# A change to a kernel

A Trainium2 kernel in raw Bass. Each change is traced through the code before it is run; then its result is given, and at the end why.

## The inputs

From the reference program:

~~~python
kernel_name = 'mk_adaln_d1_jaxref_r4_8db7de'
~~~

The reference program's inputs, by name, type and shape:

~~~text
L0_attn_in_features: float32 [8, 512, 256]
L0_attn_q_proj_weight: float32 [256, 256]
L0_attn_k_proj_weight: float32 [256, 256]
L0_attn_v_proj_weight: float32 [256, 256]
L0_attn_o_proj_weight: float32 [256, 256]
L0_ffn_ln_g: float32 [256]
L0_ffn_ln_b: float32 [256]
L0_ffn_wq: float32 [256, 256]
L0_ffn_wk: float32 [256, 256]
L0_ffn_wv: float32 [256, 256]
L0_ffn_wo: float32 [256, 256]
L0_ffn_gate_w: float32 [8, 256]
L0_ffn_w1: float32 [8, 256, 1024]
L0_ffn_b1: float32 [8, 1024]
L0_ffn_w2: float32 [8, 1024, 256]
L0_ffn_b2: float32 [8, 256]
L0_c: float32 [8, 256]
L0_wmod: float32 [256, 1536]
~~~

## The kernel

This version passes the check below. Parts that the changes do not touch are left out, as marked.

~~~python
from contextlib import ExitStack
import numpy as np
import concourse.bass as bass
from concourse import mybir
F32 = mybir.dt.float32
BF16 = mybir.dt.bfloat16
I32 = mybir.dt.int32
ALU = mybir.AluOpType
ACT = mybir.ActivationFunctionType
AX_X = mybir.AxisListType.X
P = 128
# ... lines 12 to 18 stand in the diff
WIDTH = (16, 8)
CAUSAL = (True, False)
M_PARTS = 3
SLICES = 8
# ... lines 23 to 25 left out
BLANK_SLICES = ((3, 7), (6, 7))
TILES = 2
TILE_ROWS = 64
PASSES = (2, 1)
MAX_ROW = 61
ONES_DMAS = 18
UNIT_HEADS = 8
GROUP = 4
BATCHES = 8
LOOPS = BATCHES - 2
UNITS = ((0, 1), (2, 3, 4, 5))
T_STEPS = 4
VALUES_SLOT = (3, 1)
# ... lines 39 to 45 stand in the diff
    first = head_at(k) * TILES // GROUP * TILE_ROWS
    return slice(first, first + TILE_ROWS)
# ... lines 48 to 54 stand in the diff
def attention(main, lead, beside, handed=(), hand_on=None):
    out, waiting = [], {}
    for at, item in handed:
        waiting.setdefault(at, []).append(item)
    count = max(len(main), len(lead))
    early = set()
    for p in range(count):
        for half in (range(2), range(2, SLOTS)):
# ... lines 63 to 71 left out
            for k in half:
                for item in beside.pop(p * SLOTS + k, []):
                    if item[0] == "maxima_early":
                        if p + 1 < len(lead):
                            early.add(item[1])
                            out.append(("maxima", *lead[p + 1], item[1]))
                    elif item[0] == "values_early":
                        early.add("values")
# ... lines 80 to 89 stand in the diff
                waiting.setdefault((p + NORMALISE_AFTER, TURN_SLOT), []).append(("normalise", off, a, s // T_STEPS))
        if p < len(lead) and lead[p][2] % GROUP == GROUP - 1:
            waiting.setdefault((p + ROWS_AFTER, TURN_SLOT), []).append(("max_rows", lead[p][0], lead[p][1], lead[p][2] // GROUP))
    for p, k in sorted(waiting):
        if hand_on is None:
            out += waiting[p, k]
        else:
            hand_on += [((p - count, k), (i[0], i[1] - 1, *i[2:])) for i in waiting[p, k]]
    for slot in sorted(beside):
        assert slot >= count * SLOTS
        out += [item for item in beside[slot] if not item[0].endswith("_early")]
    return out
# ... lines 102 to 110 stand in the diff
    return [("layernorm", off, n, piece) for piece in range(LN_PIECES)]
def place_layernorm(plan, at, off, n, together=1):
    for piece, item in enumerate(layernorm_items(off, n)):
        place(plan, at + piece // together, [item])
# ... lines 115 to 131 stand in the diff
        for n in range(2, 4):
            items += [*in_pieces("expert_in", off, j, n), ("gelu", off, j, n)]
# ... lines 134 to 167 stand in the diff
    before += attention([], steps_of_attention(0, 1)[:LEAD], {}, hand_on=first)
    first = sorted((at, (i[0], i[1] + 1, *i[2:])) for at, i in first)
# ... lines 170 to 195 stand in the diff
    left = []
    loop = attention(steps_of_attention(0, 1) + steps_of_attention(2, 0), ahead, beside, first, left)
# ... lines 198 to 214 stand in the diff
    place_experts(beside, 0, n1 + 15)
    place(beside, n1 + 48, [("load_gate", 1), ("load_expert_in", 1, 0), ("load_expert_out", 1, 0)])
    place(beside, n1 + 56, [("bias_part", 1, 0), ("bias_columns", 1)])
    place_experts(beside, 1, 2 * n1 + 3)
    ahead = steps_of_attention(0, 1)[LEAD:] + steps_of_attention(1, 1)
    after = attention(steps_of_attention(0, 1) + steps_of_attention(1, 1), ahead, beside, first)
    after = [item for item in after if item != ("keep_x", 2)]
# ... lines 222 to 235 left out
BANKS = ("scores0", "scores1", "scores2", "max0", "max1", "max2", "out", "side")
# ... lines 237 to 239 left out
    for name, items in plan:
        count = dict.fromkeys(BANKS, 0)
        unfinished = set()
        assert len(set(items)) == len(items)
        for item in items:
# ... lines 245 to 259 left out
        for bank in BANKS:
            begun[bank] += turns * count[bank]
    return fills, per_loop
def build(nc, x, wq1, wk1, wv1, wo1, ln_g, ln_b, wq2, wk2, wv2, wo2, w1, b1, w2, b2, c, wmod, out):
    _, S, D = x.shape
    E, _, F = w1.shape
    T = S // P
    C = D // P
    FT = F // P
    EXP_TOK = S // 2
    assert S == 512 and D == 256 and T == 4 and C == 2 and EXP_TOK == 256
    plan = sections()
    fills, per_loop = number_fills(plan)
    q_dram = [nc.dram_tensor("q_parts0", (2, SLICES, D, S), BF16, kind="Internal").ap(),
              nc.dram_tensor("q_parts1", (2, C, SLICES, P, S), BF16, kind="Internal").ap()]
    k_dram = [nc.dram_tensor("k_parts0", (2, SLICES, D, S), BF16, kind="Internal").ap(),
              nc.dram_tensor("k_parts1", (2, C, SLICES, P, S), BF16, kind="Internal").ap()]
    mod_dram = nc.dram_tensor("mod_rows", (BATCHES, 4 * D), F32, kind="Internal").ap()
    with ExitStack() as ctx:
        def sb(name, shape, dt=F32):
            return ctx.enter_context(nc.sbuf_tensor(name, shape, dt))
# ... lines 281 to 284 left out
        region = {b: psum("bank_" + b, [P, 512])[:, :] for b in BANKS}
        outb, side = region["out"], region["side"]
        ident = sb("ident", [P, P])
        causal = sb("causal", [P, S])
# ... lines 289 to 293 left out
        w_qkv = [[sb("w%s%d" % (n, a), [P, C, D]) for n in "qkv"] for a in range(2)]
        w_o = [sb("wo%d" % a, [P, C, D]) for a in range(2)]
# ... lines 296 to 298 left out
        x_in = sb("x_in", [P, T, D])
        x_again = sb("x_again", [P, T, D])
        x1 = sb("x1", [P, T, D])
        x_res = sb("x_res", [P, T, D])
        normed = [sb("normed%d" % n, [P, T, D]) for n in range(2)]
        ffn_x = normed[1]
        ffn_xT_next = sb("ffn_xT_next", [P, C, S])
        ffn_xT = sb("ffn_xT", [P, C, S])
        act_T = sb("act_T", [P, C, S])
        parts = [sb("parts%s" % n, [P, 3, C, S], BF16) for n in "qk"]
        rest = sb("rest", [P, 2, S])
# ... lines 310 to 316 left out
        heads_T = sb("heads_T", [P, C, S])
# ... lines 318 to 320 left out
        mod_bc = sb("mod_bc", [P, 3, D])
# ... lines 322 to 330 left out
        mean_var = sb("mean_var", [P, 3, T, 2])
        rstd = sb("rstd", [P, 3, T])
# ... lines 333 to 338 stand in the diff
        gate_tmp = hidden_T[0:BATCHES, 4:8, :].rearrange("b (k i) d -> b k i d", k=2)
        def stage(tile, at, shape):
            n = shape[0] * shape[1]
            flat_tile = tile[:, :, :].rearrange("p a s -> p (a s)")[:, at:at + n]
# ... lines 343 to 348 left out
        filled = {b: sem("filled_" + b) for b in BANKS}
        drained = {b: sem("drained_" + b) for b in BANKS}
# ... lines 351 to 373 left out
        rstd_made = [sem("rstd_made%d" % n) for n in range(3)]
        normed_made = [sem("normed_made%d" % n) for n in range(3)]
        top_made = [sem("top_made%d" % a) for a in range(2)]
        second_made = [sem("second_made%d" % a) for a in range(2)]
        split_made = [sem("split_made%d" % a) for a in range(2)]
# ... lines 379 to 385 left out
        x1_made = sem("x1_made")
# ... lines 387 to 395 left out
        def number(fill):
            return fill[1]
        def wait(eng, semaphore, value):
            if value > 0:
                eng.wait_ge(semaphore, value)
        def filled_by(name, item):
            return fills[name, item] if (name, item) in fills else fills[name, (*item, 0)]
        def walk(eng, share, in_pieces=False, start=False):
            for name, items in plan:
                if (name == "start") != start:
                    continue
                if not in_pieces:
                    items = [i[:-1] if i[0] in PIECES else i for i in items
                             if i[0] not in PIECES or i[-1] == PIECES[i[0]] - 1]
                for turn in range(LOOPS if name == "loop" else 1):
                    for item in items:
                        if item[0] in share:
                            fs = [(bank, turn * per_loop[bank] + n) for bank, n in filled_by(name, item)]
                            share[item[0]](item[1] + turn + (LOOPS if name == "after" else 0), fs, *item[2:])
# ... lines 415 to 443 left out
        def _(sp):
            for j in range(2):
                sp.sem_inc(y_stored[j], 1)
            sp.sem_inc(y_made, 1)
            def load_x(b, f):
# ... lines 449 to 455 stand in the diff
                sp.dma_start(mod_bc[:, :, :].rearrange("p v d -> p (v d)"),
                             mod_dram[b, 0:3 * D].partition_broadcast(P)).then_inc(mod_loaded, 16)
            def load_gate(b, f):
                wait(sp, y_made, 2 * b + 1)
                sp.dma_start(gb_bc[:, :], mod_dram[b, 3 * D:4 * D].partition_broadcast(P)).then_inc(gate_loaded, 16)
# ... lines 461 to 463 left out
            def expert_in(b, f, j, n):
                hidden_fill[0] = f[0]
            def load_expert_in(b, f, j):
# ... lines 467 to 469 left out
                else:
                    bank, _ = hidden_fill[0]
                    wait(sp, filled[bank], number(hidden_fill[0]) + 1)
                sp.dma_start(w_in[:, :, :], w1[e].rearrange("(c p) n -> p c n", p=P)).then_inc(w_in_loaded, 16)
            def load_expert_out(b, f, j):
# ... lines 475 to 483 stand in the diff
                for at, (part, n, again) in zip(FIRST_SLICES[a], (Q_COPIES, K_COPIES)[t], strict=True):
                    src = parts[t][:, part:part + 1, oc, :].broadcast_to([P, n, S]) if again else parts[t][:, part:part + n, oc, :]
                    sp.dma_start(dst[:, at:at + n, :], src).then_inc(parts_stored[a], 16)
            def stacks(b, f, u):
                a = 0 if u in UNITS[0] else 1
                d = WIDTH[a]
                buf = buffer_of(u, b)
                wait(sp, parts_stored[a], 16 * copies * (b + 1))
                wait(sp, *buffer_free(u, b))
                at = u % 2 * UNIT_HEADS
# ... lines 494 to 559 left out
        def _(pool):
# ... lines 561 to 567 left out
                               pattern=[[-1, P]], channel_multiplier=1).then_inc(const_made, 1)
            pool.affine_select(out=causal[:, S - P:S], in_=causal[:, S - P:S], compare_op=ALU.is_ge, fill=MASKED,
# ... lines 570 to 586 stand in the diff
                n = 4 * groups * b + 4 * g
                buf = g % 2
                wait(pool, drained["side"], number(f[0]) + 1)
# ... lines 590 to 592 left out
                else:
                    other, count = previous(a, b)
# ... lines 595 to 604 left out
            def scores(b, f, a, s, k):
                if not CAUSAL[a] or k < GROUP - 1:
                    return
                bank, _ = f[0]
# ... lines 609 to 613 left out
            def ffn_input(b, f, half):
                for t in range(2 * half, 2 * half + 2):
                    wait(pool, normed_made[1], T * b + t + 1)
                    pool.tensor_tensor(ffn_x[:, t, :], normed[1][:, t, :], mod_bc[:, 1, :], ALU.mult).then_inc(ffn_scaled, 1)
# ... lines 618 to 629 stand in the diff
                (bank, _), = f
                wait(pool, res_made, T * (b + 1))
                wait(pool, drained[bank], number(f[0]) + 1)
                pool.tensor_tensor(y_out[:, j, :, :], y_out[:, j, :, :], x_res[:, 2 * j:2 * j + 2, :], ALU.add)\
                    .then_inc(y_made, 1)
            def bias_part(b, f, piece):
# ... lines 636 to 666 stand in the diff
                    return
                (bank, _), = f
                wait(act, filled[bank], number(f[0]) + 1)
                if n == 1:
                    nc.scalar.activation(ffn_xT_next[:, cc, :], region[bank], ACT.Copy).then_inc(drained[bank], 1)
                else:
                    nc.scalar.activation(act_T[:, cc, :], region[bank], ACT.Identity, bias=lnb_T[:, cc:cc + 1],
                                         scale=lng_T[:, cc:cc + 1]).then_inc(drained[bank], 1)
            def scores(b, f, a, s, k):
                q0 = (s % T) * P if CAUSAL[a] else 0
                if k == 0:
                    if s >= 2:
                        wait(act, values_done[a], steps_of[a] * b + s - 1)
                    else:
                        other, count = previous(a, b)
                        wait(act, values_done[other], steps_of[other] * count - 1 + s)
                bank, _ = f[0]
# ... lines 684 to 692 stand in the diff
                groups = [h // GROUP for h in HEADS]
                if g >= 2:
                    wait(act, sums_inverted[a], groups[a] * b + g - 1)
                else:
                    other, count = previous(a, b)
                    wait(act, sums_inverted[other], groups[other] * count)
                nc.scalar.activation(out_raw[:, g % 2, :], outb[:, :], ACT.Copy).then_inc(drained["out"], 1)
            def head_features(b, f, a, cc):
                (bank, _), = f
                wait(act, filled[bank], number(f[0]) + 1)
                nc.scalar.activation(heads_T[:, cc, :], region[bank], ACT.Copy).then_inc(drained[bank], 1)
# ... lines 704 to 709 stand in the diff
                if n == 0:
# ... lines 711 to 713 left out
                for k in range(2):
                    ins = nc.scalar.activation(hidden_T[:, 2 * n + k, :], region[bank][:, k * 256:(k + 1) * 256],
                                               ACT.Gelu, bias=b1_cur[:, j, 2 * n + k:2 * n + k + 1])
                ins.then_inc(drained[bank], 1)
            def keep_v(b, f):
                wait(act, values_done[1], steps_of[1] * b)
                nc.scalar.activation(v_tile[1][:, :, :, 0:WIDTH[1]], v_next[:, :, :, :], ACT.Copy).then_inc(v_kept, 1)
            def ffn_sum(b, f, mc):
                sum_fill[0] = f[0]
            sum_fill = {}
            def keep_x(b, f):
                if sum_fill:
                    bank, _ = sum_fill[0]
# ... lines 727 to 734 stand in the diff
            for k in range(4):
                pe.matmul(outb[:, k * P:(k + 1) * P], zeros[:, :], zeros[:, :], start=True, stop=True)
            maxb = (region["max0"], region["max1"])
            pe.wait_ge(weights_in, 16 * 9)
            n = 0
            for i in range(4):
                for ic in range(C):
                    if n >= 2:
                        pe.wait_ge(pro_drained, n - 1)
                    for oc in range(C):
                        ins = pe.transpose(maxb[n % 2][:, oc * P:(oc + 1) * P], stage_w[i][:, oc, ic * P:(ic + 1) * P],
# ... lines 746 to 767 left out
            def start_fill(f):
                bank, _ = f
                wait(pe, drained[bank], number(f))
            def to_features(b, f, n, cc):
                (bank, _), = f
                start_fill(f[0])
                if n == 1:
                    wait(pe, ffn_x_made, T * (b + 1))
                    src = ffn_x
                else:
                    wait(pe, normed_made[n], T * (b + 1))
                    src = normed[n % 2]
                for t in range(T):
                    ins = pe.transpose(region[bank][:, t * P:(t + 1) * P], src[:, t, cc * P:(cc + 1) * P], ident[:, :])
                ins.then_inc(filled[bank], 1)
            def wait_drained(fs, into=None):
                for bank, n in {bank: (bank, n) for bank, n in sorted(fs)}.values():
                    if bank != into:
                        wait(pe, drained[bank], number((bank, n)) + 1)
            features_fill, scores_fill = {}, {}
# ... lines 788 to 815 stand in the diff
                u = unit_of(a, g * GROUP)
                buf = buffer_of(u, b)
                if g * GROUP % UNIT_HEADS == 0 and qt == 0 and k == 0:
                    wait(pe, stack_loaded[u], 16 * stack_dmas[u] * (b + 1))
                bank, _ = f[0]
# ... lines 821 to 861 left out
            def values(b, f, a, s):
                g, kt = s // T, s % T
                q0 = kt * P if CAUSAL[a] else 0
                if kt == 0:
                    start_fill(f[0])
                    if a == 1 and s == 0:
                        wait(pe, v_kept, b + 1)
                bank, _ = scores_fill[s % 2]
                wait(pe, drained[bank], number(scores_fill[s % 2]) + 1)
                if CAUSAL[a]:
                    wait(pe, masked_made, T * HEADS[a] // GROUP * b + s + 1)
                for k in range(GROUP):
                    ins = pe.matmul(outb[32 * k:32 * k + WIDTH[a] + 1, q0:S], v_tile[a][:, kt, g * GROUP + k, :],
                                    probs[s % 2][:, k, q0:S], start=(kt == 0), stop=(kt == T - 1),
                                    skip_group_check=True)
                ins.then_inc(values_done[a], 1)
# ... lines 878 to 889 left out
            def head_features(b, f, a, cc):
# ... lines 891 to 894 left out
                for t in range(T):
                    ins = pe.transpose(region[bank][:, t * P:(t + 1) * P], heads[:, t, cc * P:(cc + 1) * P], ident[:, :])
                ins.then_inc(filled[bank], 1)
                heads_fill[cc] = f[0]
            heads_fill = {}
            turned_fill = {}
# ... lines 901 to 916 stand in the diff
                    wait_drained(heads_fill.values(), bank)
                    start_fill(f[0])
                ins = pe.matmul(region[bank], w_o[1][:, cc, mc * P:(mc + 1) * P], heads_T[:, cc, :],
# ... lines 920 to 925 left out
            def expert_in(b, f, j, n, k):
# ... lines 927 to 941 left out
            def expert_out(b, f, j, k, part):
# ... lines 943 to 948 left out
                for ft in range(2 * part, 2 * part + 2):
                    ins = pe.matmul(region[bank][:, 0:D], hidden_T[:, ft, k * P:(k + 1) * P],
# ... lines 951 to 953 left out
            walk(pe, {"to_features": to_features_noted, "qk": qk, "v": v, "maxima": maxima,
                      "max_rows": max_rows, "scores": scores, "values": values, "normalise": normalise_noted,
                      "head_features": head_features, "attention_out": attention_out, "ffn_sum": ffn_sum,
                      "expert_in": expert_in, "expert_out": expert_out}, in_pieces=True)
        @block.vector
# ... lines 959 to 989 stand in the diff
                    for t in range(2 * piece, 2 * piece + 2):
                        v.bn_stats(stats[:, n, t, :], src[:, t, :]).then_inc(stats_made[n], 1)
                elif piece == 2:
# ... lines 993 to 1009 stand in the diff
                (bank, _), = f
                if cc == 0:
                    v.tensor_copy(mod_cur[:, :], mod_T[:, :, b:b + 1].rearrange("p k b -> p (k b)"))\
                        .then_inc(mod_cur_made, 1)
                wait(dve, filled[bank], number(f[0]) + 1)
                if cc == 0:
# ... lines 1016 to 1031 stand in the diff
                bank, _ = f[0]
                wait(dve, filled[bank], number(f[0]) + 1)
                at = head_at(k) * T + qt
                dst = neg_max[:, g % 2, at:at + 1]
# ... lines 1036 to 1051 left out
            def normalise(b, f, a, g):
# ... lines 1053 to 1057 left out
                v.reciprocal(inv, turned[:, :, :, d]).then_inc(sums_inverted[a], 1)
                wait(dve, sums_inverted[a], groups * b + g + 1)
# ... lines 1060 to 1074 stand in the diff
                for j in range(2):
                    v.tensor_copy(b1_cur[:, j, :], b1_T[:, (b * 2 + j) % E * FT:((b * 2 + j) % E + 1) * FT]).then_inc(b1_made, 1)
            def ffn_sum(b, f, mc):
# ... lines 1078 to 1081 left out
            def expert_out(b, f, j, k):
# ... lines 1083 to 1142 left out
def kernel(**inputs):
# ... lines 1144 to 1147 left out
    for name in _INS:
        a = np.ascontiguousarray(inputs[name])
        arrays[f"in_{name}_dram"] = a
        args.append(nc.dram_tensor(f"in_{name}_dram", a.shape, mybir.dt.from_np(a.dtype), kind="ExternalInput").ap())
# ... lines 1152 to 1157 left out
~~~

## The check

Each version is built for the chip and then run in the instruction-level simulator with its race detector on. The run must end, and the outputs must be finite and agree with the reference within bounds. A version can fail by a data race, a semaphore race, a deadlock, NaN or inf, wrong values, a read of memory that it has not written, or a refusal by the build. The simulator fills memory that was never written with NaN and refuses most reads of bytes that still belong to an earlier tile.

## Change 1, to the kernel above

~~~diff
--- before.py
+++ after.py
@@ -12,7 +12,8 @@
 LN_EPS = 1e-5
 GATE_MIN = 0.25
 NEWTON = 3
-ROOT_STEPS = 3 + 3 * NEWTON
+GUESS_STEPS = 3
+ROOT_STEPS = GUESS_STEPS + 1 + 4 * NEWTON
 MASKED = -1e30
 LEAD = 8
 HEADS = (16, 32)
@@ -39,7 +40,8 @@
 ROWS_AFTER = 2
 NORMALISE_AFTER = 3
 TURN_SLOT = 1
-LN_PIECES = 5 + ROOT_STEPS
+NEWTON_PIECE = 3 + GUESS_STEPS
+LN_PIECES = NEWTON_PIECE + 3
 def head_at(k):
     return k // 2 + k % 2 * (GROUP // 2)
 def tile_rows(k):
@@ -48,7 +50,7 @@
 def column_of(a, g, i, k):
     per = GROUP // TILES
     return (g % (UNIT_HEADS // GROUP) * PASSES[a] + i) * per + head_at(k) % per
-PIECES = {"qk": 2, "v": 2, "attention_out": 2, "ffn_sum": 2, "expert_in": 2, "expert_out": 4}
+PIECES = {"ffn_sum": 2, "expert_in": 2, "expert_out": 4}
 SLOTS = GROUP
 def in_pieces(*item):
     return [(*item, part) for part in range(PIECES[item[0]])]
@@ -80,10 +82,16 @@
                         out.append(("values", *main[p]))
                     else:
                         out.append(item)
-        if p < len(main) and "values" in early:
-            early.discard("values")
-        elif p < len(main):
-            waiting.setdefault((p + 1, VALUES_SLOT[main[p][1]]), []).append(("values", *main[p]))
+        if p < len(main):
+            off, a, s = main[p]
+            at = (p + 1, VALUES_SLOT[a])
+            if "values" in early:
+                early.discard("values")
+            else:
+                waiting.setdefault(at, []).append(("values", *main[p]))
+            if s % T_STEPS == T_STEPS - 1:
+                half = p * 2 + 2 + VALUES_SLOT[a] // 2 + 1
+                waiting.setdefault((half // 2, half % 2 * 2 + 1), []).append(("sums_out", *main[p]))
         if p < len(main):
             off, a, s = main[p]
             if s % T_STEPS == T_STEPS - 1:
@@ -102,9 +110,9 @@
 def place(plan, at, items, every=1):
     for n, item in enumerate(items):
         plan.setdefault(at + n * every, []).append(item)
-def place_together(plan, ats, items):
+def place_at(plan, ats, items):
     for at, item in zip(ats, items, strict=True):
-        plan.setdefault(at, []).extend(in_pieces(*item))
+        plan.setdefault(at, []).extend(in_pieces(*item) if item[0] in PIECES else [item])
 def steps_of_attention(off, a):
     return [(off, a, s) for s in range(T_STEPS * HEADS[a] // GROUP)]
 def layernorm_items(off, n):
@@ -115,17 +123,18 @@
 def features_items(off, n):
     return [("to_features", off, n, c) for c in range(2)]
 def v_items(a, off):
-    return [("v", off, a, half) for half in range(2)]
+    return [("v", off, a, t) for t in range(T_STEPS)]
 def qk_items(a, off):
-    return [("qk", off, a, t, oc) for t in range(2) for oc in range(2)]
+    return [("qk", off, a, t, oc, half) for t in range(2) for oc in range(2) for half in range(2)]
 def out_items(off):
-    return [("attention_out", off, half) for half in range(2)]
+    return [("attention_out", off, t) for t in range(T_STEPS)]
 def place_experts(plan, off, at):
     place(plan, at, [("head_features", off, 1, 0), ("head_features", off, 1, 1)], SLOTS)
-    place_together(plan, (at + 2 * SLOTS, at + 3 * SLOTS), [("ffn_sum", off, 0), ("ffn_sum", off, 1)])
+    place_at(plan, (at + 2 * SLOTS, at + 3 * SLOTS), [("ffn_sum", off, 0), ("ffn_sum", off, 1)])
     place(plan, at + 3 * SLOTS, [("keep_x", off + 1)])
     for j, start in ((0, at + 4 * SLOTS), (1, at + 8 * SLOTS)):
         items = plan.setdefault(start, [])
+        items.append(("gelu_table", off, j))
         for n in range(2):
             items += [*in_pieces("expert_in", off, j, n), ("gelu", off, j, n)]
         items += [("values_early",), ("maxima_early", 0), ("maxima_early", 1)]
@@ -134,34 +143,32 @@
         items += [("maxima_early", 2), ("maxima_early", 3)]
         if j == 0:
             items.append(("load_expert_in", off, 1))
-        place_together(plan, (start + SLOTS, start + 2 * SLOTS), [("expert_out", off, j, k) for k in range(2)])
+        place_at(plan, (start + 2, start + 2 * SLOTS), [("expert_out", off, j, k) for k in range(2)])
         if j == 0:
             plan[start + 2 * SLOTS].append(("load_expert_out", off, 1))
 def sections():
     start = [("load_x", 0), *layernorm_items(0, 0)]
     before = [("load_mod", 0), *features_items(0, 0), ("load_x", 1)]
-    for item in v_items(0, 0) + qk_items(0, 0):
-        before += in_pieces(*item)
+    before += v_items(0, 0) + qk_items(0, 0)
     before += [("stacks", 0, 0), ("stacks", 0, 1), *layernorm_items(1, 0), *features_items(1, 0),
                ("load_residual", 0), ("load_gate", 0)]
     ahead = steps_of_attention(0, 0) + steps_of_attention(1, 0)
     before += attention([], ahead[:LEAD], {})
     beside = {}
-    place_together(beside, (1, 5, 9, 13), qk_items(0, 1))
+    place_at(beside, range(1, 17, 2), qk_items(0, 1))
     place(beside, 18, [("stacks", 1, 0)])
     place(beside, 36, [("stacks", 1, 1)])
-    for item in v_items(0, 1):
-        beside.setdefault(67, []).extend(in_pieces(*item))
+    place_at(beside, (67, 67, 69, 69), v_items(0, 1))
     place(beside, 76, [("head_features", 0, 0, 0), ("head_features", 0, 0, 1)])
-    place_together(beside, (78, 80), out_items(0))
+    place_at(beside, (78, 78, 80, 80), out_items(0))
     place(beside, 82, [("load_residual", 1)])
     place_layernorm(beside, 82, 0, 1, 4)
     place(beside, 87, [("ffn_input", 0, 0), ("ffn_input", 0, 1), ("load_mod", 1)])
     place(beside, 93, features_items(0, 1))
     place_layernorm(beside, 90, 0, 2, 4)
     place(beside, 96, features_items(0, 2))
-    place_together(beside, (98, 100), v_items(1, 0))
-    place_together(beside, (103, 106, 109, 112), qk_items(1, 0))
+    place_at(beside, (98, 98, 100, 100), v_items(1, 0))
+    place_at(beside, (103, 103, 106, 106, 109, 109, 111, 111), qk_items(1, 0))
     place(beside, 114, [("stacks", 0, 2), ("stacks", 0, 3), ("keep_v", 0), ("keep_x", 0)])
     first = []
     before += attention(steps_of_attention(0, 0) + steps_of_attention(1, 0), ahead[LEAD:], beside, hand_on=first)
@@ -170,26 +177,27 @@
     n1 = SLOTS * T_STEPS * HEADS[1] // GROUP
     beside = {}
     place(beside, 0, [("load_x", 2), ("load_expert_in", 0, 0), ("load_expert_out", 0, 0), ("stacks", 0, 4)])
-    place(beside, 2, [("bias_part", 0, 0), ("bias_columns", 0)])
-    place(beside, 11, [("head_features", 1, 0, 0), ("head_features", 1, 0, 1)], 4)
-    place_layernorm(beside, 12, 2, 0)
-    place_together(beside, (23, 27), out_items(1))
+    place(beside, 7, [("bias_part", 0, 0), ("bias_columns", 0)])
+    place_at(beside, (11, 13), [("head_features", 1, 0, 0), ("head_features", 1, 0, 1)])
+    place(beside, 12, layernorm_items(2, 0), 2)
+    place_at(beside, (15, 17, 19, 23), out_items(1))
     place(beside, 28, [("load_residual", 2)])
-    place(beside, 31, features_items(2, 0), 4)
-    place_together(beside, (39, 43), v_items(0, 2))
+    place_at(beside, (29, 33), features_items(2, 0))
+    place_at(beside, range(35, 67, 4), qk_items(0, 2))
+    place_at(beside, range(67, 83, 4), v_items(0, 2))
     place(beside, 35, [("stacks", 0, 5)])
-    place_together(beside, (47, 51, 55, 59), qk_items(0, 2))
-    place(beside, 34, layernorm_items(1, 1), 2)
-    place(beside, 68, [("ffn_input", 1, 0), ("ffn_input", 1, 1), ("load_mod", 2)])
-    place(beside, 79, features_items(1, 1), 4)
-    place_layernorm(beside, 78, 1, 2)
-    place(beside, 71, [("stacks", 2, 0)])
-    place(beside, 97, features_items(1, 2), 2)
-    place_together(beside, (103, 107), v_items(1, 1))
+    place(beside, 30, layernorm_items(1, 1), 3)
+    place(beside, 60, [("ffn_input", 1, 0), ("ffn_input", 1, 1), ("load_mod", 2)])
+    place_at(beside, (77, 81), features_items(1, 1))
+    place(beside, 70, layernorm_items(1, 2), 2)
+    place(beside, 75, [("stacks", 2, 0)])
+    place_at(beside, (91, 93), features_items(1, 2))
+    place_at(beside, (95, 97, 99, 103), v_items(1, 1))
     place(beside, 103, [("stacks", 2, 1)])
-    place_together(beside, (111, 115, 119, 123), qk_items(1, 1))
-    place(beside, n1 + 7, [("stacks", 1, 2), ("keep_v", 1)])
-    place(beside, n1 + 35, [("stacks", 1, 3)])
+    place_at(beside, range(107, 139, 4), qk_items(1, 1))
+    place(beside, n1 + 7, [("keep_v", 1)])
+    place(beside, n1 + 18, [("stacks", 1, 2)])
+    place(beside, n1 + 36, [("stacks", 1, 3)])
     place_experts(beside, 0, n1 + 15)
     place(beside, n1 + 64, [("load_gate", 1)])
     ahead = steps_of_attention(0, 1)[LEAD:] + steps_of_attention(2, 0) + steps_of_attention(1, 1)[:LEAD]
@@ -198,17 +206,17 @@
     assert first == sorted(left)
     beside = {}
     place(beside, 0, [("stacks", 0, 4), ("load_expert_in", 0, 0), ("load_expert_out", 0, 0)])
-    place(beside, 2, [("bias_part", 0, 0), ("bias_columns", 0)])
-    place(beside, 11, [("head_features", 1, 0, 0), ("head_features", 1, 0, 1)], 4)
-    place_together(beside, (19, 23), out_items(1))
-    place_layernorm(beside, 26, 1, 1, 2)
-    place(beside, 35, [("ffn_input", 1, 0), ("ffn_input", 1, 1)])
-    place(beside, 43, features_items(1, 1), 4)
-    place_layernorm(beside, 42, 1, 2, 2)
+    place(beside, 7, [("bias_part", 0, 0), ("bias_columns", 0)])
+    place_at(beside, (11, 13), [("head_features", 1, 0, 0), ("head_features", 1, 0, 1)])
+    place_at(beside, (15, 17, 19, 23), out_items(1))
+    place_layernorm(beside, 24, 1, 1)
+    place(beside, 34, [("ffn_input", 1, 0), ("ffn_input", 1, 1)])
+    place_layernorm(beside, 44, 1, 2)
     place(beside, 35, [("stacks", 0, 5)])
-    place(beside, 53, features_items(1, 2), 2)
-    place_together(beside, (59, 63), v_items(1, 1))
-    place_together(beside, (67, 71, 75, 79), qk_items(1, 1))
+    place_at(beside, (55, 57), features_items(1, 2))
+    place_at(beside, (59, 61, 63, 65, 67, 71, 75, 77), qk_items(1, 1))
+    place_at(beside, (79, 81, 83, 87), v_items(1, 1))
+    place_at(beside, (91, 93), features_items(1, 1))
     for u, at in zip(UNITS[1], (88, 103, 135, 167), strict=True):
         place(beside, at, [("stacks", 1, u)])
     place(beside, n1 + 3, [("keep_v", 1)])
@@ -333,6 +341,7 @@
         root = sb("root", [P, 3, 2, T])
         c_T = sb("c_T", [P, C, BATCHES])
         silu = sb("silu", [P, 3, C, BATCHES])
+        spare = sb("spare", [P, 1])
         ones = y_out[0:P // SLICES, 0, :, :].rearrange("p t d -> p (t d)").bitcast(BF16)[:, 0:S]
         blank = x_res[:, :, :].rearrange("p t d -> p (t d)").bitcast(BF16).rearrange("p (i s) -> p i s", s=S)
         mod_row = hidden_T[0:BATCHES, 0:4, :]
@@ -449,7 +458,7 @@
                 wait(sp, normed_made[0], T * b)
                 sp.dma_start(x_in[:, :, :], x[b].rearrange("(t p) d -> p t d", p=P)).then_inc(x_loaded, 16)
             def load_residual(b, f):
-                wait(sp, x1_made, 2 * b)
+                wait(sp, x1_made, T * b)
                 sp.dma_start(x_again[:, :, :], x[b].rearrange("(t p) d -> p t d", p=P)).then_inc(residual_loaded, 16)
             def load_mod(b, f):
                 wait(sp, ffn_x_made, T * b)
@@ -475,9 +484,10 @@
                 e = (b * 2 + j) % E
                 wait(sp, y_made, 2 * b + j + 1)
                 sp.dma_start(w_out[:, :, :], w2[e].rearrange("(f p) n -> p f n", p=P)).then_inc(w_out_loaded, 16)
-            def qk(b, f, a, t, oc):
-                n = 2 * t + oc
-                wait(sp, split_made[a], 4 * b + n + 1)
+            def qk(b, f, a, t, oc, half):
+                if half == 0:
+                    return
+                wait(sp, split_made[a], 8 * b + 2 * (2 * t + oc) + 2)
                 dram = (q_dram, k_dram)[t][a][b % 2]
                 dst = dram[:, oc * P:(oc + 1) * P, :] if a == 0 else dram[oc]
                 dst = dst.rearrange("i p s -> p i s")
@@ -570,17 +580,18 @@
                                base=0, pattern=[[-1, P]], channel_multiplier=1).then_inc(const_made, 1)
             pool.memset(ones, 1.0).then_inc(ones_made, 1)
             pool.memset(blank, 0.0).then_inc(ones_made, 1)
-            def qk(b, f, a, t, oc):
-                n = 4 * b + 2 * t + oc
-                buf = (2 * t + oc) % 2
+            def qk(b, f, a, t, oc, half):
+                n = 8 * b + 2 * (2 * t + oc) + half
+                buf = oc % 2
+                cols = slice(half * (S // 2), (half + 1) * (S // 2))
                 bank, _ = f[0]
                 wait(pool, drained[bank], number(f[0]) + 1)
                 if t == 0 and oc == 0:
                     other, count = previous(a, b)
                     wait(pool, parts_stored[other], 16 * copies * count)
-                pool.tensor_copy(parts[t][:, 1, oc, :], rest[:, buf, :]).then_inc(second_made[a], 1)
+                pool.tensor_copy(parts[t][:, 1, oc, cols], rest[:, buf, cols]).then_inc(second_made[a], 1)
                 wait(pool, second_made[a], n + 1)
-                pool.tensor_tensor(parts[t][:, 2, oc, :], rest[:, buf, :], parts[t][:, 1, oc, :], ALU.subtract)\
+                pool.tensor_tensor(parts[t][:, 2, oc, cols], rest[:, buf, cols], parts[t][:, 1, oc, cols], ALU.subtract)\
                     .then_inc(split_made[a], 1)
             def max_rows(b, f, a, g):
                 groups = HEADS[a] // GROUP
@@ -618,12 +629,11 @@
                 for t in range(2 * half, 2 * half + 2):
                     wait(pool, ffn_scaled, T * b + t + 1)
                     pool.tensor_tensor(ffn_x[:, t, :], ffn_x[:, t, :], mod_bc[:, 2, :], ALU.add).then_inc(ffn_x_made, 1)
-            def attention_out(b, f, half):
-                (bank, _), = f
-                rows = slice(2 * half, 2 * half + 2)
+            def attention_out(b, f, t):
+                (bank, _), = f
                 wait(pool, residual_loaded, 16 * (b + 1))
                 wait(pool, drained[bank], number(f[0]) + 1)
-                pool.tensor_tensor(x1[:, rows, :], x1[:, rows, :], x_again[:, rows, :], ALU.add).then_inc(x1_made, 1)
+                pool.tensor_tensor(x1[:, t, :], x1[:, t, :], x_again[:, t, :], ALU.add).then_inc(x1_made, 1)
             def expert_out(b, f, j, k):
                 if k == 0:
                     return
@@ -636,31 +646,68 @@
                 wait(pool, gate_loaded, 48 * (b + 1))
                 for j in range(2):
                     pool.tensor_tensor(b2_bc[:, j, :], b2_bc[:, j, :], gb_bc[:, :], ALU.mult).then_inc(bias_gated, 1)
-                wait(pool, x1_made, 2 * (b + 1))
+                wait(pool, x1_made, T * (b + 1))
                 for j in range(2):
                     wait(pool, bias_gated, 2 * b + j + 1)
                     for t in range(2 * j, 2 * j + 2):
                         pool.tensor_tensor(x_res[:, t, :], x1[:, t, :], b2_bc[:, j, :], ALU.add).then_inc(res_made, 1)
-            walk(pool, {"qk": qk, "max_rows": max_rows, "scores": scores, "ffn_input": ffn_input, "bias_part": bias_part,
+            turned_fill = {}
+            def to_features(b, f, n, cc):
+                turned_fill[n] = f[0]
+            def layernorm(b, f, n, piece):
+                src = (x_in, x1, ffn_x)[n]
+                dst = normed[n % 2]
+                if piece < NEWTON_PIECE:
+                    return
+                if piece == NEWTON_PIECE:
+                    for step in range(GUESS_STEPS, ROOT_STEPS):
+                        newton_step(b, n, step)
+                    return
+                half = piece - NEWTON_PIECE - 1
+                if half == 0:
+                    wait(pool, rstd_made[n], ROOT_STEPS * (b + 1))
+                    for user in ((0, 2), (1,), (0, 2))[n]:
+                        if user in turned_fill:
+                            bank, _ = turned_fill[user]
+                            wait(pool, filled[bank], number(turned_fill[user]) + 1)
+                for t in range(2 * half, 2 * half + 2):
+                    pool.tensor_scalar(dst[:, t, :], src[:, t, :], mean_var[:, n, t, 0:1], rstd[:, n, t:t + 1],
+                                       ALU.subtract, ALU.mult).then_inc(normed_made[n], 1)
+            def newton_step(b, n, part):
+                a, y, t = root[:, n, 0, :], rstd[:, n, :], root[:, n, 1, :]
+                wait(pool, rstd_made[n], ROOT_STEPS * b + part)
+                if part == GUESS_STEPS:
+                    ins = pool.tensor_scalar(a, a, -0.5, None, ALU.mult)
+                elif part % 4 == 0:
+                    ins = pool.tensor_tensor(t, y, y, ALU.mult)
+                elif part % 4 == 1:
+                    ins = pool.tensor_tensor(t, t, a, ALU.mult)
+                elif part % 4 == 2:
+                    ins = pool.tensor_scalar(t, t, 1.5, None, ALU.add)
+                else:
+                    ins = pool.tensor_tensor(y, t, y, ALU.mult)
+                ins.then_inc(rstd_made[n], 1)
+            walk(pool, {"layernorm": layernorm}, start=True)
+            walk(pool, {"layernorm": layernorm, "to_features": to_features, "qk": qk, "max_rows": max_rows, "scores": scores, "ffn_input": ffn_input, "bias_part": bias_part,
                         "attention_out": attention_out, "expert_out": expert_out})
         @block.scalar
         def _(act):
             act.wait_ge(small_in, 64)
             nc.scalar.activation(silu[:, 0, :, :], c_T[:, :, :], ACT.Exp, scale=-1.0).then_inc(silu_exp, 1)
-            def qk(b, f, a, t, oc):
+            def qk(b, f, a, t, oc, half):
                 (bank, n), = f
                 wait(act, filled[bank], number(f[0]) + 1)
-                if t == 0 and oc == 0:
+                if t == 0 and oc == 0 and half == 0:
                     other, count = previous(a, b)
                     wait(act, parts_stored[other], 16 * copies * count)
-                nc.scalar.activation(parts[t][:, 0, oc, :], region[bank], ACT.Copy).then_inc(top_made[a], 1)
-            def v(b, f, a, half):
+                cols = slice(half * (S // 2), (half + 1) * (S // 2))
+                nc.scalar.activation(parts[t][:, 0, oc, cols], region[bank][:, 0:S // 2], ACT.Copy).then_inc(top_made[a], 1)
+            def v(b, f, a, t):
                 (bank, n), = f
                 wait(act, filled[bank], number(f[0]) + 1)
                 d = WIDTH[a]
                 dst = v_tile[0] if a == 0 else v_next
-                nc.scalar.activation(dst[:, 2 * half:2 * half + 2, :, 0:d],
-                                     region[bank].rearrange("p (t h d) -> p t h d", t=2, d=d), ACT.Copy)\
+                nc.scalar.activation(dst[:, t, :, 0:d], region[bank][:, 0:D].rearrange("p (h d) -> p h d", d=d), ACT.Copy)\
                     .then_inc(drained[bank], 1)
             def to_features(b, f, n, cc):
                 if n == 0:
@@ -684,9 +731,7 @@
                 wait(act, filled[bank], number(f[0]) + 1)
                 nc.scalar.activation(probs[s % 2][:, head_at(k), q0:S], region[bank][:, q0:S], ACT.Exp,
                                      scale=float(WIDTH[a]) ** -0.5).then_inc(drained[bank], 1)
-            def values(b, f, a, s):
-                if s % T != T - 1:
-                    return
+            def sums_out(b, f, a, s):
                 g = s // T
                 steps = T * HEADS[a] // GROUP
                 wait(act, values_done[a], steps * b + s + 1)
@@ -704,6 +749,8 @@
             hidden_fill = {}
             def expert_in(b, f, j, n):
                 hidden_fill[n] = f[0]
+            def gelu_table(b, f, j):
+                nc.scalar.activation(spare[:, :], causal[:, 0:1], ACT.Gelu)
             def gelu(b, f, j, n):
                 bank, _ = hidden_fill[n]
                 wait(act, filled[bank], number(hidden_fill[n]) + 1)
@@ -727,8 +774,8 @@
                     wait(act, drained[bank], number(sum_fill[0]) + 1)
                 nc.scalar.activation(ffn_xT[:, :, :], ffn_xT_next[:, :, :], ACT.Copy).then_inc(x_kept, 1)
             walk(act, {"keep_v": keep_v, "keep_x": keep_x, "ffn_sum": ffn_sum,
-                       "qk": qk, "v": v, "to_features": to_features, "scores": scores, "values": values,
-                       "head_features": head_features, "expert_in": expert_in, "gelu": gelu})
+                       "qk": qk, "v": v, "to_features": to_features, "scores": scores, "sums_out": sums_out,
+                       "head_features": head_features, "expert_in": expert_in, "gelu_table": gelu_table, "gelu": gelu})
         @block.tensor
         def _(pe):
             pe.wait_ge(const_made, 7)
@@ -788,28 +835,25 @@
             def to_features_noted(b, f, n, cc):
                 to_features(b, f, n, cc)
                 features_fill[n, cc] = f[0]
-            def qk(b, f, a, t, oc, cc):
-                (bank, _), = f
-                if cc == 0:
-                    if t == 0 and oc == 0:
-                        wait_drained([features_fill[2 * a, c2] for c2 in range(C)], bank)
-                    start_fill(f[0])
-                ins = pe.matmul(region[bank], w_qkv[a][t][:, cc, oc * P:(oc + 1) * P], act_T[:, cc, :],
-                                start=(cc == 0), stop=(cc == C - 1))
-                if cc == C - 1:
-                    ins.then_inc(filled[bank], 1)
-            def v(b, f, a, half, k):
-                (bank, _), = f
-                if k == 0:
-                    if half == 0:
-                        wait_drained([features_fill[2 * a, cc] for cc in range(C)], bank)
-                    start_fill(f[0])
-                t = 2 * half + k
+            def qk(b, f, a, t, oc, half):
+                (bank, _), = f
+                if t == 0 and oc == 0 and half == 0:
+                    wait_drained([features_fill[2 * a, c2] for c2 in range(C)], bank)
+                start_fill(f[0])
+                cols = slice(half * (S // 2), (half + 1) * (S // 2))
                 for cc in range(C):
-                    ins = pe.matmul(region[bank][:, k * D:(k + 1) * D], act_T[:, cc, t * P:(t + 1) * P],
-                                    w_qkv[a][2][:, cc, :], start=(cc == 0), stop=(cc == C - 1))
-                if k == 1:
-                    ins.then_inc(filled[bank], 1)
+                    ins = pe.matmul(region[bank][:, 0:S // 2], w_qkv[a][t][:, cc, oc * P:(oc + 1) * P], act_T[:, cc, cols],
+                                    start=(cc == 0), stop=(cc == C - 1))
+                ins.then_inc(filled[bank], 1)
+            def v(b, f, a, t):
+                (bank, _), = f
+                if t == 0:
+                    wait_drained([features_fill[2 * a, cc] for cc in range(C)], bank)
+                start_fill(f[0])
+                for cc in range(C):
+                    ins = pe.matmul(region[bank][:, 0:D], act_T[:, cc, t * P:(t + 1) * P], w_qkv[a][2][:, cc, :],
+                                    start=(cc == 0), stop=(cc == C - 1))
+                ins.then_inc(filled[bank], 1)
             maxima_fill, pair_bank = {}, {}
             def maxima(b, f, a, s, k):
                 g, qt = s // T, s % T
@@ -901,16 +945,13 @@
             def normalise_noted(b, f, a, g):
                 normalise(b, f, a, g)
                 turned_fill[0] = f[0]
-            def attention_out(b, f, half, k):
-                (bank, _), = f
-                if k == 0:
-                    start_fill(f[0])
-                t = 2 * half + k
+            def attention_out(b, f, t):
+                (bank, _), = f
+                start_fill(f[0])
                 for cc in range(C):
-                    ins = pe.matmul(region[bank][:, k * D:(k + 1) * D], heads_T[:, cc, t * P:(t + 1) * P],
-                                    w_o[0][:, cc, :], start=(cc == 0), stop=(cc == C - 1))
-                if k == 1:
-                    ins.then_inc(filled[bank], 1)
+                    ins = pe.matmul(region[bank][:, 0:D], heads_T[:, cc, t * P:(t + 1) * P], w_o[0][:, cc, :],
+                                    start=(cc == 0), stop=(cc == C - 1))
+                ins.then_inc(filled[bank], 1)
             def ffn_sum(b, f, mc, cc):
                 (bank, _), = f
                 if cc == 0:
@@ -959,31 +1000,23 @@
         def _(dve):
             v = nc.vector
             maxb = (region["max0"], region["max1"])
-            def inverse_root(b, n, part):
+            def first_guess(b, n, part):
                 a, y, t = root[:, n, 0, :], rstd[:, n, :], root[:, n, 1, :]
-                def then(ins):
-                    ins.then_inc(rstd_made[n], 1)
                 if part:
                     wait(dve, rstd_made[n], ROOT_STEPS * b + part)
                 if part == 0:
-                    then(v.tensor_scalar(a, mean_var[:, n, :, 1], LN_EPS, None, ALU.add))
+                    ins = v.tensor_scalar(a, mean_var[:, n, :, 1], LN_EPS, None, ALU.add)
                 elif part == 1:
-                    then(v.tensor_scalar(t.bitcast(I32), a.bitcast(I32), 1, None, ALU.logical_shift_right))
-                elif part == 2:
-                    then(v.tensor_scalar(y.bitcast(I32), t.bitcast(I32), -1.0, float(0x5F3759DF), ALU.mult, ALU.add))
-                elif part % 3 == 0:
-                    then(v.scalar_tensor_tensor(out=t, in0=y, scalar=-0.5, in1=y, op0=ALU.mult, op1=ALU.mult))
-                elif part % 3 == 1:
-                    then(v.tensor_tensor(t, t, a, ALU.mult))
+                    ins = v.tensor_scalar(t.bitcast(I32), a.bitcast(I32), 1, None, ALU.logical_shift_right)
                 else:
-                    then(v.scalar_tensor_tensor(out=y, in0=t, scalar=1.5, in1=y, op0=ALU.add, op1=ALU.mult))
+                    ins = v.tensor_scalar(y.bitcast(I32), t.bitcast(I32), -1.0, float(0x5F3759DF), ALU.mult, ALU.add)
+                ins.then_inc(rstd_made[n], 1)
             def layernorm(b, f, n, piece):
                 src = (x_in, x1, ffn_x)[n]
-                dst = normed[n % 2]
                 if n == 0 and piece == 0:
                     wait(dve, x_loaded, 16 * (b + 1))
                 elif n == 1 and piece < 2:
-                    wait(dve, x1_made, 2 * b + piece + 1)
+                    wait(dve, x1_made, T * b + 2 * piece + 2)
                 elif n == 2 and piece < 2:
                     wait(dve, ffn_x_made, T * b + 2 * piece + 2)
                 if piece < 2:
@@ -993,17 +1026,10 @@
                     for t in range(T):
                         wait(dve, stats_made[n], T * b + t + 1)
                         v.bn_aggr(mean_var[:, n, t, :], stats[:, n, t, :]).then_inc(moments_made[n], 1)
-                elif piece < 3 + ROOT_STEPS:
+                elif piece < 3 + GUESS_STEPS:
                     if piece == 3:
                         wait(dve, moments_made[n], T * (b + 1))
-                    inverse_root(b, n, piece - 3)
-                else:
-                    half = piece - 3 - ROOT_STEPS
-                    if half == 0:
-                        wait(dve, rstd_made[n], ROOT_STEPS * (b + 1))
-                    for t in range(2 * half, 2 * half + 2):
-                        v.tensor_scalar(dst[:, t, :], src[:, t, :], mean_var[:, n, t, 0:1], rstd[:, n, t:t + 1],
-                                        ALU.subtract, ALU.mult).then_inc(normed_made[n], 1)
+                    first_guess(b, n, piece - 3)
             def to_features(b, f, n, cc):
                 if n:
                     return
@@ -1016,16 +1042,17 @@
                     wait(dve, mod_cur_made, b + 1)
                 v.tensor_scalar(act_T[:, cc, :], region[bank], mod_cur[:, C + cc:C + cc + 1], mod_cur[:, cc:cc + 1],
                                 ALU.mult, ALU.add).then_inc(drained[bank], 1)
-            def qk(b, f, a, t, oc):
-                (bank, _), = f
-                n = 2 * t + oc
-                wait(dve, top_made[a], 4 * b + n + 1)
-                if n >= 2:
-                    wait(dve, split_made[a], 4 * b + n - 1)
+            def qk(b, f, a, t, oc, half):
+                (bank, _), = f
+                n = 2 * (2 * t + oc) + half
+                wait(dve, top_made[a], 8 * b + n + 1)
+                if n >= 4:
+                    wait(dve, split_made[a], 8 * b + n - 3)
                 else:
                     other, count = previous(a, b)
-                    wait(dve, split_made[other], 4 * count)
-                v.tensor_tensor(rest[:, n % 2, :], region[bank], parts[t][:, 0, oc, :], ALU.subtract)\
+                    wait(dve, split_made[other], 8 * count)
+                cols = slice(half * (S // 2), (half + 1) * (S // 2))
+                v.tensor_tensor(rest[:, oc % 2, cols], region[bank][:, 0:S // 2], parts[t][:, 0, oc, cols], ALU.subtract)\
                     .then_inc(drained[bank], 1)
             def maxima(b, f, a, s, k):
                 g, qt = s // T, s % T
@@ -1060,15 +1087,13 @@
                 dst = heads[:, :, g * GROUP * d:(g + 1) * GROUP * d].rearrange("p t (k d) -> p t k d", d=d)
                 v.tensor_tensor(dst, turned[:, :, :, 0:d], inv.unsqueeze(3).broadcast_to([P, T, GROUP, d]), ALU.mult)\
                     .then_inc(drained["side"], 1)
-            def attention_out(b, f, half):
+            def attention_out(b, f, t):
                 (bank, _), = f
                 wait(dve, filled[bank], number(f[0]) + 1)
-                if half == 0:
+                if t == 0:
                     wait(dve, mod_loaded, 16 * (b + 1))
                     wait(dve, res_made, T * b)
-                rows = slice(2 * half, 2 * half + 2)
-                v.tensor_tensor(x1[:, rows, :], region[bank].rearrange("p (t d) -> p t d", t=2),
-                                mod_bc[:, 0:1, :].broadcast_to([P, 2, D]), ALU.mult).then_inc(drained[bank], 1)
+                v.tensor_tensor(x1[:, t, :], region[bank][:, 0:D], mod_bc[:, 0, :], ALU.mult).then_inc(drained[bank], 1)
             def bias_columns(b, f):
                 if b > 0:
                     wait(dve, y_made, 2 * b + 1)
~~~

### Trace

1. Hunks in order.
 - Constants: ROOT_STEPS = 3+1+12 = 16, NEWTON_PIECE = 6, LN_PIECES = 9.
 - PIECES keeps only the ffn and expert items.
 - `attention` adds `sums_out`, which evacuates bank out.
 - `place_at` replaces `place_together`; v and attention_out become 4 items, qk becomes 8; a `gelu_table` item is added.
 - All three sections get new slots.
 - `spare` is [P,1].
 - SP: `load_residual` waits T*b, and qk waits on split_made with base 8b.
 - Pool: qk halves, attention_out per t, `bias_part` wait, Newton steps and the normalise writes to normed[0/1].
 - ACT: qk, v, sums_out, gelu_table.
 - PE: qk, v, attention_out.
 - DVE: first_guess, layernorm, qk and attention_out.

2. Is the Newton arithmetic right? Part 3 makes a = -0.5a. Parts 4, 5, 6, 7 give t = y·y, t = t·a, t = t+1.5, y = t·y. Parts 8-11 and 12-15 repeat this. The last part is 15, so rstd_made gains 3 from DVE and 13 from Pool, 16 in all. Normalise pieces are 7 and 8, with half 0 and 1. Every Pool step waits for `ROOT_STEPS * b + part`, so each same-engine read of a fresh value has a semaphore.

3. Two engines now increment rstd_made[n], and DVE part 0 of batch b has no wait on it. Can DVE run into Pool's batch b-1?
 - n=0: stats wait x_loaded 16(b+1); `load_x` waits normed_made[0] ≥ 4b, which Pool reaches only after normalising b-1.
 - n=1: stats wait x1_made ≥ 4b+2. That needs DVE attention_out(b), behind mod_loaded 16(b+1), behind `wait(sp, ffn_x_made, T * b)`, behind normed_made[1] ≥ 4b.
 - n=2: stats wait ffn_x_made ≥ 4b+2, posted by Pool instructions queued behind normalise(b-1, 2), which itself waited for 16b. Each Q7 core finishes its share of one instruction before the next, on the same partitions, so the reads are over too.
 The same chains protect mean_var, root and rstd.

4. x1 is now read by Pool in normalise(b,1). DVE attention_out(b+1) overwrites it after mod_loaded, whose chain includes normed_made[1] ≥ 4(b+1). x_in is guarded by load_x.

5. normed[0] and normed[1] are written by Pool while PE may transpose them. Pool records `turned_fill[n] = f[0]` and waits for filled. Loop order: n=0 normalise at 26 and 28 follows the previous turn's features n=2 (91, 93). Features n=0 run at 29, 33; n=2 normalise at 84, 86 waits on users 0 and 2. n=1 normalise at 51, 54 waits on user 1 (77, 81 of the previous turn). DVE bn_stats of ffn_x is finished because Pool's own n=2 normalise waited for rstd_made[2]. These close.

6. qk counts. n = 4t+2oc+half runs 0..7. DVE writes rest[oc, cols]; the earlier user is n-4, and `split_made 8b+n-3` is exactly its completion. For n<4 the wait is 8*count. ACT top_made 8b+n+1 and Pool second_made n+1 match. SP stores on half 1 after 8b+2(2t+oc)+2: first pair 2, middle 6, last 8. Both column halves are there.

7. sums_out placement. For a=0, main[p]: values at (p+1,3), sums_out at half 2p+4 = (p+2,1), next values at (p+2,3), normalise at (p+3,1). For a=1: values (p+1,1), sums_out half 2p+3 = (p+1,3), next values (p+2,1). Does the a=0 to a=1 change invert anything? sums_out of p and values of p+1 both land on (p+2,1). Across a section boundary the handed item and the values of main[0] both stand at (1,1). Away from that shared slot `start_fill` on out never waits for a later ACT item; at it, ACT's sums_out waits only for values_done and sums_inverted of earlier items.

8. Early values: loop slot 159 is p=39, k=3, s=7, a=0. Its sums_out is at (41,1), the next values at (41,3). In "after" slot 159 has a=1, sums_out (40,3), next (41,1). out_raw reuse waits for sums_inverted of g-2, or the previous pass's last normalise at first+2, while the earliest new sums_out is at (first+4,3). `assert first == sorted(left)`: "before" hands sums_out (off 1) at (31+2-32,1) = (1,1); the loop hands it at (47+2-48,1) with off 2-1 = 1. Equal.

9. Slot lists under strict zip: range(1,17,2) = 8, range(35,67,4) = 8, range(67,83,4) = 4, range(107,139,4) = 8, the "after" qk list = 8, v lists = 4, out lists = 4. All fit.

10. act_T lifetime in the loop: features(2,0) 29/33, qk 35..63, v 67..79, features(1,2) 91/93, v 95..103, qk 107..135. A writer waits on filled of a transpose queued behind the old readers, and MATMULs complete in program order, as the Trainium skill's TensorE page states. Features(1,1) at 77/81 write ffn_xT_next, read at 155. In "after", features n=2 at 55/57, qk 59..77, v 79..87, features n=1 at 91/93, keep_x at 155: ordered.

11. v_tile[0] in "before": t=0,1 stay at 67, t=2,3 move to 69; the first new values is at (17,3) = 71. The loop writes it at 67..79, between a=0 passes. keep_v(1) at 135 comes after the last a=1 values at (32,1) = 129.

12. heads_T: head_features at 11, 13 and attention_out at 15. PE attention_out waits only `start_fill`; it is safe if the banks coincide or another wait covers it. Bank assignment is left out. "before" already had 76, 77 and 78, so this adjacency is not new; it cannot be settled further from the printed lines.

13. Stacks: (1,2) at 146 precedes lead step 40 (and the early maxima at 159); (1,3) at 164 precedes the next turn. (2,0) at 75 precedes slot 96, and (2,1) at 103 precedes 128. bias_part at 7 precedes attention_out at 15, which needs res_made 4b. buffer_free is left out.

14. x1_made is 4 per batch: load_residual T*b, bias T*(b+1), DVE 4b+2 and 4b+4. All printed uses agree.

15. gelu_table reads causal column 0 on ACT. PE waited for const_made, and ACT has long followed PE and Pool work. spare is never read, and the following gelu's drain is awaited by PE before the next table item. Does walk find fills for the new item names? number_fills' body is left out; items with no bank already pass through it.

16. Legality: Pool touches only SBUF; a pointer-scalar tensor_scalar there has the same form as on DVE. PSUM fills are 256 fp32, inside one bank; v reshapes 16×16 and 32×8 = 256. Pool's start walk depends on DVE guesses that depend only on the x load.

17. Weighing: no printed line fails. The riskiest new access is Pool writing normed[n%2] under PE's transposes, closed by `wait(pool, filled[bank], number(turned_fill[user]) + 1)`. Remaining doubt is heads_T bank assignment and the unseen numbering. Forecast: it will pass.

Verdict before the run: it passes the check (chance of passing: 80 in 100).

### Result

The version passed the check.

## Why change 1 passed

A near version deadlocked:

~~~text
DeadlockException: Deadlock detected!
simulate(): machine quiescent with 15 timeline(s) still parked — deadlock:
  Core 0: PE waits for PL, PL waits for PE.
  Core 0: PE is stuck at I-10139 (Matmult, kernel.py:827): normed_made0 (Sem146) is 8 and must be >= 12. PL I-1741 (TensorScalarPtr, kernel.py:673) would add 1, but comes 1 instruction after I-1740, where PL is stuck; 23 more instructions would add to it.
  Core 0: PL is stuck at I-1740 (EventSemaphore, just before kernel.py:673): filled_side (Sem107) is 76 and must be >= 77. PE I-10142 (Matmult, kernel.py:827) would add 1, but comes 3 instructions after I-10139, where PE is stuck; 499 more instructions would add to it.
[cut]
~~~

From that version to this one (the hunks that bear on the fault; one other is left out):

~~~diff
--- before.py
+++ after.py
@@ -41,5 +41,6 @@
 NORMALISE_AFTER = 3
 TURN_SLOT = 1
-LN_PIECES = 5 + ROOT_STEPS
+NEWTON_PIECE = 3 + GUESS_STEPS
+LN_PIECES = NEWTON_PIECE + 3
 def head_at(k):
     return k // 2 + k % 2 * (GROUP // 2)
@@ -179,5 +180,5 @@
     place(beside, 7, [("bias_part", 0, 0), ("bias_columns", 0)])
     place_at(beside, (11, 13), [("head_features", 1, 0, 0), ("head_features", 1, 0, 1)])
-    place_layernorm(beside, 12, 2, 0)
+    place(beside, 12, layernorm_items(2, 0), 2)
     place_at(beside, (15, 17, 19, 23), out_items(1))
     place(beside, 28, [("load_residual", 2)])
@@ -186,8 +187,8 @@
     place_at(beside, range(67, 83, 4), v_items(0, 2))
     place(beside, 35, [("stacks", 0, 5)])
-    place(beside, 26, layernorm_items(1, 1), 2)
+    place(beside, 30, layernorm_items(1, 1), 3)
     place(beside, 60, [("ffn_input", 1, 0), ("ffn_input", 1, 1), ("load_mod", 2)])
     place_at(beside, (77, 81), features_items(1, 1))
-    place_layernorm(beside, 70, 1, 2)
+    place(beside, 70, layernorm_items(1, 2), 2)
     place(beside, 75, [("stacks", 2, 0)])
     place_at(beside, (91, 93), features_items(1, 2))
@@ -657,11 +658,11 @@
                 src = (x_in, x1, ffn_x)[n]
                 dst = normed[n % 2]
-                step = piece - 3
-                if step < GUESS_STEPS:
+                if piece < NEWTON_PIECE:
                     return
-                if step < ROOT_STEPS:
-                    newton_step(b, n, step)
+                if piece == NEWTON_PIECE:
+                    for step in range(GUESS_STEPS, ROOT_STEPS):
+                        newton_step(b, n, step)
                     return
-                half = step - ROOT_STEPS
+                half = piece - NEWTON_PIECE - 1
                 if half == 0:
                     wait(pool, rstd_made[n], ROOT_STEPS * (b + 1))
~~~

The fragile spot is the order of Pool's normalise against the transposes that read its result. In `to_features` PE runs `wait(pe, normed_made[n], T * (b + 1))`. Pool's `to_features` records `turned_fill[n] = f[0]`, and its next normalise waits for that fill. So the first normalise piece, which holds that wait, must stand before the features items in the plan.

In the loop, `LN_PIECES = NEWTON_PIECE + 3` gives 9 pieces. `place(beside, 12, layernorm_items(2, 0), 2)` puts pieces 7 and 8 at slots 26 and 28, ahead of `place_at(beside, (29, 33), features_items(2, 0))`.

The near version had `LN_PIECES = 5 + ROOT_STEPS`, 21 pieces, placed one per slot from 12. Pieces 19 and 20 fell at 31 and 32, after the features item at 29. Pool had then recorded the very fill that needs the normalised tile. The message shows it: at b = 2 PE needs `normed_made0` 12 and has 8, while Pool needs `filled_side` 77. The first instruction that would add it is PE I-10142, three instructions past the stuck I-10139. I-10139 and I-10142 fit the first and last of the four transposes.

The near version had a second inversion, not run: pieces 19 and 20 of `layernorm_items(1, 1)` at 64 and 66, after `ffn_input` at 60 on the same Pool queue. Now they stand at 51 and 54. The rule comes from the code's waits and the message.

On a chip. No chip run of this version is shown, and a pass in the simulator leaves that open.

The trace in hindsight. The forecast was right. Step 5 decided it: it recounted normalise at 26 and 28, features at 29 and 33, and n=1 normalise at 51 and 54. It used those slots to exclude an overwrite under PE's transposes and did not state that the same wait becomes a cycle if normalise follows the features item. Step 17 named that wait as the closing line, on the same ground. Steps 12, 13 and 15 rested partly on left-out lines: the bank of heads_T's readers, `buffer_free` and `number_fills`. The pass settles those doubts for the simulator only.

To carry over. When work moves to another engine and is cut into a different number of plan pieces, recompute the slot of the last producer piece. Check that it precedes the consumer item, above all where the producer waits on the last recorded fill of that consumer.
